# A change to a kernel

A Trainium2 kernel in raw Bass. Each change is traced through the code before it is run; then its result is given, and at the end why.

## The inputs

From the reference program:

~~~python
kernel_name = 'mk_lm_tower_d1_tok_ids1024_r4_c5c45f'
~~~

The reference program's inputs, by name, type and shape:

~~~text
x: int32 [64, 128]
L0_tok_token_table: float32 [12500, 128]
L0_tok_op_table: float32 [10, 128]
L0_tok_var_table: float32 [10, 128]
L0_tok_const_table: float32 [10, 128]
L0_tok_struct_table: float32 [10, 128]
L0_tok_special_table: float32 [12460, 128]
L0_attn_W_qkv: float32 [256, 768]
L0_attn_b_qkv: float32 [768]
L0_attn_W_proj: float32 [256, 256]
L0_attn_b_proj: float32 [256]
L0_ffn_sim_matrix: float32 [256, 16]
L0_ffn_gates: float32 [16]
L0_ffn_q_proj: float32 [16, 256, 128]
L0_ffn_k_proj: float32 [16, 256, 128]
L0_ffn_v_proj: float32 [16, 256, 128]
L0_ffn_o_proj: float32 [16, 128, 256]
~~~

## The kernel

This version passes the check below. Parts that the changes do not touch are left out, as marked.

~~~python
from contextlib import ExitStack
import concourse.bass as bass
from concourse import mybir
F32 = mybir.dt.float32
F32R = mybir.dt.float32r
I32 = mybir.dt.int32
U32 = mybir.dt.uint32
ALU = mybir.AluOpType
ACT = mybir.ActivationFunctionType
AX_X = mybir.AxisListType.X
P = 128
LN_EPS = 1e-5
NORM_EPS = 1e-12
DEN_EPS = 1e-6
MASKED = -1.0e30
P1_STEPS = ["ln1_stats", "ln1_moments", "ln2_stats", "ln2_moments", "roots_in", "roots", "centers", "x1_normed", "x1_turned", "x1_T", "x1_lo", "qk_product", "v_product", "qk_negative", "qk_exp", "v_copied",
            "phi", "phi_q_turned", "kv_product", "phi_q_T", "kv_masked", "attn_sums", "attn_den", "attn_z",
# ... lines 18 to 25 left out
class Tile:
    def __init__(self, c, j=None, turns=None):
        self.c, self.j = c, j
        self.p, self.q = c % 2, c % 4
        self.t = c if j is None else j * 4 + c
        self.half = c // 2 if j is None else j * 2 + c // 2
        self.quarter = c // 4 if j is None else j + c // 4
        self.turns, self.eighth = turns, None
        if turns is not None or j is None:
            self.eighth = c // 8 if j is None else turns + c // 8
    def shift(self, k):
        return Tile(self.c + k, self.j, self.turns)
    @property
    def exists(self):
        return self.j is not None or self.c >= 0
    def inside(self, n):
        return self.j is not None or 0 <= self.c < n
def run(eng, step, first, last, low, high, turn=4):
    for c in range(first, low):
        step(Tile(c))
    with eng.Fori(0, (high + 1 - low) // turn) as j:
        for k in range(turn):
            step(Tile(low + k, j) if turn == 4 else Tile(low + k, j * 2, j))
    for c in range(high + 1, last + 1):
        step(Tile(c))
def build(nc, x_turned, embed, W_qkv, b_qkv, W_proj, b_proj, sim_matrix, gates, q_proj, k_proj, v_proj, o_proj, out):
    T, B = x_turned.shape
    C = embed.shape[1]
# ... lines 54 to 58 left out
    HG = P // D
    G = C // P
    KVW = P + 2
    NUMW = P + HG
    HALF_SCALE = float(HD) ** -0.25
    REGION = (B + 1) * T
    PAIR_TILES = 2 * B + E
    WEIGHTS_FROM, DUMMIES_FROM = 7, 20
    QUAD = 4
    GROUPS = [(t, QUAD) for t in range(0, B - 8, QUAD)] + [(t, 2) for t in range(B - 8, B, 2)]
    N_ROOTS = B + 3
    N_X2, N_RAW = 10, 4
    LAST_STEP = B + 3
    TAIL_STEP = B - 3
    EARLY_TOKENS = B // 2
    EARLY = 2 * EARLY_TOKENS - E
    EARLY_Y = 6
    BIAS_LOW = 32
    OSLOT = E // 2
    POOL_SLOTS = (0, 3, 6)
    DVE_SLOTS = [s for s in range(OSLOT) if s not in POOL_SLOTS]
    N_POOLED = 2 * len(POOL_SLOTS) - 2
    assert T == P and HD == P and C == 2 * P and E == 16 and B == 4 * E and PAIR_TILES % 8 == 0
    assert EARLY <= 2 * EARLY_TOKENS - (E - 1) and EARLY % 24 == 0 and PAIR_TILES - EARLY <= P
    sorted_x = nc.dram_tensor("sorted_x", [E * REGION + E * P, C], F32, kind="Internal").ap()
    sorted_y = nc.dram_tensor("sorted_y", [PAIR_TILES * P, Y], F32, kind="Internal").ap()
    h2_rows = nc.dram_tensor("h2_rows", [B, T, C], F32, kind="Internal").ap()
    with ExitStack() as ctx:
        def sb(name, shape, dt=F32):
            return ctx.enter_context(nc.sbuf_tensor(name, shape, dt))
        def sem(name):
            return ctx.enter_context(nc.semaphore(name))
        def sems(name, n):
            return [sem(f"{name}{i}") for i in range(n)]
        ident = sb("ident", [P, P])
        x1T = sb("x1T", [P, C])
        causal, earlier = x1T[:, 0:P], x1T[:, P:2 * P]
        head_mask = sb("head_mask", [P, P])
        head_of_row = sb("head_of_row", [P, HG])
        ones = sb("ones", [P, P])
        ones_r = sb("ones_r", [P, P], F32R)
        earlier_r = sb("earlier_r", [P, P], F32R)
        ident_r = sb("ident_r", [P, P], F32R)
# ... lines 102 to 108 stand in the diff
        tile_row = sb("tile_row", [P, 1])
        waiter = sb("waiter", [P, 8])
        bias = sb("bias", [P, 3 * C], F32R)
        gate_bias = sb("gate_bias", [P, E])
        gate_tmp = sb("gate_tmp", [P, E])
        ids = sb("ids", [P, B], U32)
        w_attn = sb("w_attn", [P, CH, 3 * C])
        wq = [sb(f"wq_{n}", [P, E, CH, Y], F32R) for n in ("hi", "lo")]
        wo = [sb(f"wo_{n}", [P, E, C], F32R) for n in ("hi", "lo")]
        sim = sb("sim", [P, CH, E])
        sim_sq = sb("sim_sq", [P, CH, E])
        sim_norm = sb("sim_norm", [P, E])
        sim_inv = sb("sim_inv", [P, E])
        simn = sb("simn", [P, CH, E])
        h4 = sb("h4", [P, 4, C])
        h2 = [sb(f"h2_{p}", [P, C]) for p in range(2)]
        stats = sb("stats", [P, 4, 6])
        moments = sb("moments", [P, N_ROOTS, 2, 2])
        roots_in = sb("roots_in", [P, N_ROOTS, 3])
        roots = sb("roots", [P, N_ROOTS, 3])
        centers = sb("centers", [P, N_ROOTS, 2])
        x1 = sb("x1", [P, C])
        x2T = sb("x2T", [P, C])
        qk_neg = sb("qk_neg", [P, 2 * C])
        qk_e = sb("qk_e", [P, 2 * C])
        phi = sb("phi", [P, 2 * C])
        vx = sb("vx", [P, G, KVW])
        pqT = sb("pqT", [P, G, P])
        kvm = sb("kvm", [P, G, NUMW])
        den = sb("den", [P, G, HG])
        zden = sb("zden", [P, G, HG])
        attn = sb("attn", [P, C])
        scaled = sb("scaled", [P, QUAD, E])
        top = sb("top", [P, B, 8])
        top_at = sb("top_at", [P, B, 8], U32)
        energy = sb("energy", [P, QUAD])
        is_one = sb("is_one", [P, QUAD, E])
# ... lines 146 to 164 left out
        before = sb("before", [P, E])
# ... lines 166 to 219 left out
        ps_sums = ps_sumb[:, 0:G * NUMW].rearrange("p (g n) -> p g n", g=G)
        ps_logits = [ps_gate[:, n * QUAD * E:(n + 1) * QUAD * E].rearrange("p (t e) -> p t e", e=E) for n in range(2)]
        ps_rank = ps_sumb[:, G * NUMW:G * NUMW + QUAD * E].rearrange("p (t e) -> p t e", e=E)
        ps_count = ps_sumb[:, G * NUMW + QUAD * E:G * NUMW + QUAD * E + E]
        ps_early = ps_sumb[0:1, G * NUMW + QUAD * E + E:G * NUMW + QUAD * E + E + 2 * EARLY]
# ... lines 225 to 229 left out
        done = {s: sem(s) for s in P1_STEPS + GATE_STEPS + P2_STEPS + DENSE_STEPS + P3_STEPS}
# ... lines 231 to 238 left out
        routed = sem("routed")
        routed_v = sem("routed_v")
        bias_cleared = sem("bias_cleared")
        ids_loaded = sem("ids_loaded")
        inputs_loaded = sem("inputs_loaded")
        attn_loaded = sem("attn_loaded")
        dummies_zeroed = sem("dummies_zeroed")
        ident_ready = sem("ident_ready")
        moments_set = sem("moments_set")
        consts_base = sem("consts_base")
        consts_ready = sem("consts_ready")
        setup_v = sem("setup_v")
        setup_own = sem("setup_own")
        setup_p = sem("setup_p")
        setup_a = sem("setup_a")
        setup_t = sem("setup_t")
        table_v = sem("table_v")
        gate_own = sem("gate_own")
        table_t = sem("table_t")
        tables_ready = sem("tables_ready")
        fill_ready = sem("fill_ready")
        regions_filled = sem("regions_filled")
        pair_loaded = sems("pair_loaded", 8)
        y_stored = sems("y_stored", 4)
        y_stored_early = sems("y_stored_early", EARLY_Y // 2)
        early_v = sem("early_v")
        early_ready = sem("early_ready")
        y_ready = sem("y_ready")
        dense_loaded = sem("dense_loaded")
        dense_product = sem("dense_product")
        dense_added = sem("dense_added")
        dense_stored = sem("dense_stored")
        pairs_placed = sem("pairs_placed")
        y_filled = sem("y_filled")
        pairs_gathered = sems("pairs_gathered", 2)
        h2_loaded = sems("h2_loaded", 2)
        stored = sems("stored", 2)
        o_product = sem("o_product")
# ... lines 277 to 283 stand in the diff
            if g >= 0:
                eng.wait_ge(done[step], g + 1)
        def group_at(last):
            for g, (first, n) in enumerate(GROUPS):
                if first + n - 1 == last:
                    return g
            return None
        def group_of(t):
            return next(g for g, (first, n) in enumerate(GROUPS) if first <= t < first + n)
        def groups_ended(t):
            return sum(first + n - 1 <= t for first, n in GROUPS)
        def scatters_at(step):
            n_late = 2 * (B - 12)
            late = {B - 5: 2, B - 4: 3, B - 3: 3, B - 2: 4, B - 1: 4, B + 1: 4, B + 3: 4}
            if step <= B - 6:
                t = step - 7
                return [(t, n) for n in range(2)] if t >= 0 else []
            from_ = n_late + sum(k for at, k in late.items() if at < step)
            return [(m // 2, m % 2) for m in range(from_, from_ + late.get(step, 0))]
        def rows_before(g):
            return sum(n + 1 for _, n in GROUPS[:g])
        def over_quad(t, n):
            return t[:, :].unsqueeze(1).broadcast_to([P, n, E])
        def over_experts(t, n):
            return t.unsqueeze(2).broadcast_to([P, n, E])
        def weights_at(i):
            n = i - WEIGHTS_FROM
            return [n] if 0 <= n < 3 * E else []
        def o_weight_at(i):
            n = i.c - EARLY - 8
            return 3 * E + n if 0 <= n < E else None
        def scatter_done(eng, t):
            if t >= 0:
                eng.wait_ge(scattered[t % N_X2], 32 * (t // N_X2) + 32)
        def after(eng, step, tile):
            if tile.exists:
                eng.wait_ge(done[step] if isinstance(step, str) else step, tile.t + 1)
# ... lines 321 to 363 left out
        def run1(eng, step, last=TAIL_STEP - 1):
            for c in range(-7, last + 1):
                step(Tile(c))
        def run_early(eng, step, tail):
            for c in range(-2, EARLY):
                tail(c)
                step(Tile(c))
        def run2(eng, step):
            for c in range(EARLY, PAIR_TILES + 1):
                step(Tile(c))
        def run3(eng, step):
            for c in range(-4, B + 1):
                step(Tile(c))
# ... lines 377 to 411 left out
        def weight_lo(dve, n):
            dve.wait_ge(weights_hi, n + 1)
            dve.tensor_tensor(quarter_of((wq[1], wo[1]), n), like(n), quarter_of((wq[0], wo[0]), n).bitcast(F32),
                              ALU.subtract).then_inc(weights_lo, 1)
        block = ctx.enter_context(nc.Block())
        @block.sync
        def _(sp):
# ... lines 419 to 424 left out
            def step1(i):
                if 0 <= i.c - DUMMIES_FROM < E:
                    n = i.c - DUMMIES_FROM
                    if n == 0:
                        sp.wait_ge(consts_ready, N_CONSTS)
                    sp.dma_start(sorted_x[E * REGION + n * P:E * REGION + (n + 1) * P, :], zeros[:, :]
                                 ).then_inc(dummies_zeroed, 16)
                for n in weights_at(i.c):
# ... lines 433 to 459 left out
            after(sp, "h2", Tile(B - 5))
            for c in range(4):
                load_pair(Tile(c))
            step1(Tile(TAIL_STEP - 2))
            step1(Tile(TAIL_STEP - 1))
            after(sp, "kv_product", Tile(B - 1))
            after(sp, "qk_exp", Tile(B - 1))
            for c in range(4, 8):
                load_pair(Tile(c))
            step1(Tile(TAIL_STEP))
            for c in range(EARLY):
# ... lines 471 to 483 left out
                load_pair(Tile(c + 8))
                if c >= 2 and c % 2 == 0:
                    store_pair(Tile(c - 2))
            store_pair(Tile(EARLY - 2))
# ... lines 488 to 525 left out
            def step3(i):
                tile = i.shift(1)
                if tile.inside(B):
                    added_done(sp, tile.shift(-2), DVE_SLOTS[0], 0)
                    sp.dma_start(row_x[:, tile.p, :], h2_rows[tile.t]).then_inc(h2_loaded[tile.p], 16)
                tile = i.shift(-1)
                if tile.inside(B):
                    after(sp, "out_sum", tile)
                    sp.dma_start(out[tile.t], row_x[:, 2 + tile.p, :]).then_inc(stored[tile.p], 16)
            run3(sp, step3)
            for p in range(2):
                sp.wait_ge(stored[p], 16 * (B // 2))
        @block.gpsimd
        def _(pool):
            def offsets(index):
                return bass.IndirectOffsetOnAxis(ap=index, axis=0)
            def gather_rows(tile):
                if tile.inside(B):
                    pool.indirect_dma_start(out=h[tile.c % 8], out_offset=None, in_=embed,
                                            in_offset=offsets(ids[:, tile.c:tile.c + 1])
                                            ).then_inc(rows_gathered[tile.q], 16)
            pool.memset(bias_raw, 0.0).then_inc(bias_cleared, 1)
            pool.memset(ident[:, :], 0.0).then_inc(ident_ready, 1)
            pool.memset(moments[:, :, :, :], 1.0).then_inc(moments_set, 1)
            pool.wait_ge(ident_ready, 1)
            pool.affine_select(out=ident[:, :], in_=ident[:, :], compare_op=ALU.not_equal, fill=1.0, base=0,
                               pattern=[[-1, P]], channel_multiplier=1).then_inc(ident_ready, 1)
            pool.memset(causal, 0.0).then_inc(consts_base, 1)
            pool.memset(head_mask[:, :], 1.0).then_inc(consts_base, 1)
            pool.memset(head_of_row[:, :], 1.0).then_inc(consts_base, 1)
            pool.memset(earlier, 1.0).then_inc(consts_base, 1)
            pool.memset(ones[:, :], 1.0).then_inc(consts_ready, 1)
            pool.memset(minus_half[:, :], -0.5).then_inc(consts_ready, 1)
            pool.wait_ge(ids_loaded, 16)
            gather_rows(Tile(0))
            pool.memset(zeros[:, :], 0.0).then_inc(consts_ready, 1)
            pool.memset(vx[:, :, :], 1.0).then_inc(consts_ready, 1)
# ... lines 563 to 568 stand in the diff
            pool.iota(tile_no[:, :], pattern=[[P, 1]], base=0, channel_multiplier=1,
                      allow_small_or_imprecise_dtypes=True).then_inc(consts_ready, 1)
            pool.iota(tile_row[:, :], pattern=[[P * P, 1]], base=0, channel_multiplier=P,
                      allow_small_or_imprecise_dtypes=True).then_inc(consts_ready, 1)
            pool.iota(region_start[:, :], pattern=[[REGION, E]], base=0, channel_multiplier=0,
                      allow_small_or_imprecise_dtypes=True).then_inc(consts_ready, 1)
            pool.wait_ge(consts_base, 4)
            pool.affine_select(out=causal, in_=causal, compare_op=ALU.is_ge, fill=MASKED, base=0,
                               pattern=[[-1, P]], channel_multiplier=1).then_inc(consts_ready, 1)
            pool.affine_select(out=earlier, in_=earlier, compare_op=ALU.is_ge, fill=0.0, base=-1,
                               pattern=[[1, P]], channel_multiplier=-1).then_inc(consts_ready, 1)
            hm = head_mask[:, :].rearrange("p (h d) -> p h d", d=D)
            pool.affine_select(out=hm, in_=hm, compare_op=ALU.is_ge, fill=0.0, base=0,
                               pattern=[[-D, HG], [0, D]], channel_multiplier=1).then_inc(consts_base, 1)
            pool.affine_select(out=head_of_row[:, :], in_=head_of_row[:, :], compare_op=ALU.is_ge, fill=0.0,
                               base=0, pattern=[[-D, HG]], channel_multiplier=1).then_inc(consts_base, 1)
            pool.wait_ge(consts_base, 6)
            pool.affine_select(out=hm, in_=hm, compare_op=ALU.is_ge, fill=0.0, base=D - 1,
                               pattern=[[D, HG], [0, D]], channel_multiplier=-1).then_inc(consts_ready, 1)
            pool.affine_select(out=head_of_row[:, :], in_=head_of_row[:, :], compare_op=ALU.is_ge, fill=0.0,
                               base=D - 1, pattern=[[D, HG]], channel_multiplier=-1).then_inc(consts_ready, 1)
            pool.wait_ge(consts_ready, N_CONSTS)
            waits_taken = [0]
            def take_wait():
                n = waits_taken[0] % 8
                waits_taken[0] += 1
                pool.tensor_tensor(waiter[:, n:n + 1], ones[:, 0:1], ones[:, 0:1], ALU.add)
            first_gathers = {-5: (1,), -4: (2,), -3: (3, 4)}
            def step1(i):
                row = i.c + 4
                if 0 <= row < N_ROOTS:
                    pool.wait_ge(done["roots_in"], row + 1)
                    pool.tensor_tensor(roots[:, row, :], roots_in[:, row, :], minus_half[:, 0:3], ALU.pow
                                       ).then_inc(done["roots"], 1)
                if i.c == -1:
                    pool.wait_ge(setup_v, 4)
                    pool.tensor_tensor(sim_inv[:, :], sim_norm[:, :], minus_half[:, :], ALU.pow
                                       ).then_inc(setup_p, 1)
                for t in first_gathers.get(i.c, (i.c + 7,) if i.c >= -2 else ()):
                    gather_rows(Tile(t))
# ... lines 609 to 634 left out
            def dense_way():
                def token_tile(t, first):
                    pool.wait_ge(done["dense_moments"], t + 1)
                    pool.tensor_tensor(roots_in[:, 0, 0:1], moments[:, 0, 0, 1:2], eps[:, 0:1], ALU.add
# ... lines 639 to 666 left out
            def step3(i):
                tile = i.shift(4)
                if tile.inside(B):
                    pool.tensor_copy(pair_now[tile.q][:, :],
                                     pair_at[:, bass.ds(tile.t, 1), :].rearrange("p o n -> p (o n)")
                                     ).then_inc(done["pair_picked"], 1)
                    after(pool, "pair_picked", tile)
                    after(pool, "qkv_sum", tile.shift(-2))
                    take_wait()
                    for n in range(2):
                        pool.indirect_dma_start(out=row_y[:, 2 * tile.p + n, :], out_offset=None, in_=sorted_y,
                                                in_offset=offsets(pair_now[tile.q][:, n:n + 1])
                                                ).then_inc(pairs_gathered[tile.p], 16)
                if i.inside(B):
                    for s in POOL_SLOTS:
                        add_part(i, s)
            run3(pool, step3)
        @block.scalar
        def _(act):
            act.dma_start(w_attn[:, :, :], W_qkv.rearrange("(c p) n -> p c n", p=P)).then_inc(attn_loaded, 16)
            act.wait_ge(inputs_loaded, 64)
            act.activation(gate_bias[:, :], gate_tmp[:, :], ACT.Exp, scale=-1.0).then_inc(setup_a, 1)
            act.copy(bias[:, :], bias_raw).then_inc(setup_a, 1)
            act.wait_ge(attn_loaded, 16)
            act.copy(w_attn_s[0], w_attn[:, :, :]).then_inc(setup_a, 1)
            act.wait_ge(consts_ready, N_CONSTS)
            act.copy(earlier_r[:, :], earlier)
            act.copy(ident_r[:, :], ident[:, :])
            act.copy(causal_r[:, :], causal)
            act.copy(ones_r[:, :], ones[:, :]).then_inc(setup_a, 1)
            def second_norm(tile):
                t = tile.c
                scatter_done(act, t - N_X2)
                after(act, "centers", tile.shift(3))
                act.activation(x2[t % N_X2], h2[tile.p][:, :], ACT.Identity, scale=roots[:, t + 3, 1:2],
                               bias=centers[:, t + 3, 1:2]).then_inc(done["x2_normed"], 1)
            def second_turned(tile):
# ... lines 704 to 710 stand in the diff
                    act.activation(qk_neg[:, :], ps_qk[:, :], ACT.Relu, scale=-1.0
                                   ).then_inc(done["qk_negative"], 1)
                    after(act, "qk_negative", tile)
                    after(act, "phi", tile.shift(-1))
                    act.activation(qk_e[:, :], qk_neg[:, :], ACT.Exp, scale=-1.0).then_inc(done["qk_exp"], 1)
                tile = i.shift(4)
                if tile.inside(B):
                    t = tile.c
                    after(act, "x1_turned", tile.shift(-1))
                    after(act, "centers", tile)
                    act.activation(x1[:, :], h[t % 8], ACT.Identity, scale=roots[:, t, 0:1],
                                   bias=centers[:, t, 0:1]).then_inc(done["x1_normed"], 1)
                if i.shift(1).inside(B):
                    second_norm(i.shift(1))
                tile = i.shift(3)
                if tile.inside(B):
                    after(act, "v_product", tile)
                    after(act, "kv_product", tile.shift(-1))
                    act.copy(vx[:, :, 0:P], ps_v[:, 0:C].rearrange("p (g n) -> p g n", g=G)
                             ).then_inc(done["v_copied"], 1)
                tile = i.shift(4)
                if tile.inside(B):
                    after(act, "x1_turned", tile)
                    after(act, "v_product", tile.shift(-1))
                    act.copy(x1T_s[0], ps_x1[:, 0:C]).then_inc(done["x1_T"], 1)
                tile = i.shift(3)
                if tile.inside(B):
                    after(act, "phi_q_turned", tile)
                    after(act, "attn_sums", tile.shift(-1))
                    act.copy(pqT[:, :, :].rearrange("p g t -> p (g t)"), ps_pq[:, 0:C]
                             ).then_inc(done["phi_q_T"], 1)
                if i.shift(1).inside(B):
                    second_turned(i.shift(1))
                for n in weights_at(i.c):
                    weight_hi(act, n)
            run1(act, step1)
            def split_and_copy(i):
                tile = i.shift(2)
                if tile.inside(PAIR_TILES):
                    after(act, "pair_product", tile.shift(-4))
                    after(act, "pair_turned", tile)
                    act.copy(split[tile.q][0][:, :, :].rearrange("p c t -> p (c t)"),
                             ps_turn[tile.p][:, 0:C]).then_inc(done["pair_hi"], 1)
                if i.inside(PAIR_TILES) and i.p:
                    if i.c < EARLY_Y:
                        act.wait_ge(weights_lo, 3 * E)
                    y_landed(act, i)
                    after(act, "pair_copied", i.shift(-1))
                    after(act, "pair_product", i)
# ... lines 760 to 765 stand in the diff
                    second_turned(Tile(B - 2))
                    second_norm(Tile(B - 1))
                if k == 11:
                    second_turned(Tile(B - 1))
            run_early(act, split_and_copy, tail)
            def sorted_way():
                def step2(i):
                    split_and_copy(i)
                    if i.c == EARLY + 1:
                        act.wait_ge(weights_v, 3)
                        act.activation(gates_open[:, :], gap[:, :], ACT.Exp).then_inc(weights_a, 1)
                    if o_weight_at(i) is not None:
                        weight_hi(act, o_weight_at(i))
                run2(act, step2)
            def dense_way():
                act.wait_ge(weights_v, 2)
                act.activation(gates_shifted, gates_shifted, ACT.Exp).then_inc(weights_a, 1)
                for e in range(E):
                    weight_hi(act, 3 * E + e)
                def token_tile(t, first):
                    act.wait_ge(done["dense_turned"], t + 1)
                    act.copy(split[0][0][:, :, :].rearrange("p c t -> p (c t)"), ps_turn[0][:, 0:C]
                             ).then_inc(done["dense_hi"], 1)
                every_tile(act, token_tile)
            branch(act, sorted_way, dense_way)
            def scale_slot(tile, s):
                k = POOL_SLOTS.index(s)
                if k == 0:
                    after(act, "o_weights", tile)
                    added_done(act, tile.shift(-1), DVE_SLOTS[0], 1)
                pooled_done(act, tile.shift(-1), s)
                product_done(act, tile, s)
                part, ps = o_part[k], o_bank(tile, s)
                for j in range(2):
                    e = 2 * s + j
                    act.mul(part[:, j, :], ps[:, j * C:(j + 1) * C], rwo[tile.p][:, e:e + 1]).then_inc(o_scaled, 1)
            def step3(i):
                tile = i.shift(1)
                if tile.inside(B):
                    after(act, "scores_negmax", tile)
                    act.activation(pr[:, :], score, ACT.Exp, bias=sneg[:, 0:1], accum_out=psumm[:, 0:1]
# ... lines 807 to 837 left out
        def _(dve):
# ... lines 839 to 842 left out
            def bias_split():
                dve.wait_ge(setup_a, 2)
                last_row = slice(BIAS_LOW, BIAS_LOW + 1)
                dve.tensor_tensor(bias[last_row, :], bias_raw[last_row, :], bias[last_row, :].bitcast(F32),
# ... lines 847 to 919 left out
            def experts_chosen(g):
# ... lines 921 to 924 left out
                after(dve, "logits_product", Tile(first + n - 1))
# ... lines 926 to 958 left out
                if g:
                    dve.wait_ge(done["earlier_rows"], before - 1)
                    dve.tensor_copy(before_rows[:, 0, :], before_rows[:, GROUPS[g - 1][1], :].bitcast(F32)
                                    ).then_inc(done["earlier_rows"], 1)
                gate_wait(f"is_two {g}")
                dve.tensor_tensor(top_two[:, 0:n, :], is_one[:, 0:n, :], is_two[:, 0:n, :], ALU.add
                                  ).then_inc(gate_own, gate_count("top_two"))
                gate_wait("top_two")
                for t in range(n):
                    if before + t:
                        dve.wait_ge(done["earlier_rows"], before + t)
                    dve.tensor_tensor(before_rows[:, t + 1, :], before_rows[:, t, :].bitcast(F32),
                                      top_two[:, t, :].bitcast(F32), ALU.add).then_inc(done["earlier_rows"], 1)
            def rows_placed(g):
                first, n = GROUPS[g]
                tiles = slice(first, first + n)
                quad_done(dve, "rank_product", g)
                if g == EARLY_GROUP:
                    early_link(dve.tensor_copy(tiles_i[:, :], ps_count))
                if g == EARLY_GROUP + 3:
                    dve.tensor_copy(early_i[0:1, :, :].rearrange("p n t -> p (n t)"), ps_early
                                    ).then_inc(early_ready, 1)
                dve.tensor_tensor(ranks[:, 0:n, :], ps_rank[:, 0:n, :], over_quad(region_start, n), ALU.add
                                  ).then_inc(done["ranks"], 1)
                quad_done(dve, "ranks", g)
                dve.tensor_tensor(picked[:, 0, 0:n, :], ranks[:, 0:n, :], is_one[:, 0:n, :], ALU.mult
                                  ).then_inc(gate_own, gate_count("place_one"))
                dve.tensor_tensor(picked[:, 1, 0:n, :], ranks[:, 0:n, :], is_two[:, 0:n, :], ALU.mult
                                  ).then_inc(gate_own, gate_count("place_two"))
                gate_wait("place_one")
                dve.tensor_reduce(pair_in_x[:, tiles, 0], picked[:, 0, 0:n, :], AX_X, ALU.add)
                gate_wait("place_two")
                dve.tensor_reduce(pair_in_x[:, tiles, 1], picked[:, 1, 0:n, :], AX_X, ALU.add
                                  ).then_inc(gate_own, gate_count("position"))
                gate_wait("position")
                dve.tensor_copy(position_u[:, tiles, :], pair_in_x[:, tiles, :]).then_inc(done["position_index"], 1)
            def centers_formed(row):
# ... lines 996 to 1007 stand in the diff
                                  zden[:, :, :].unsqueeze(3).broadcast_to([P, G, HG, D]), ALU.mult
                                  ).then_inc(done["attn"], 1)
            def residual_added(tile):
                landed_half(dve, h2_stored, tile.shift(-2))
                after(dve, "x2_normed", tile.shift(-2))
                after(dve, "attn", tile)
                dve.tensor_tensor(h2[tile.p][:, :], h[tile.c % 8], attn[:, :], ALU.add).then_inc(done["h2"], 1)
# ... lines 1015 to 1020 stand in the diff
            def root_inputs(row, tile):
                after(dve, "ln1_moments", Tile(min(row, B - 1)))
                after(dve, "ln2_moments", tile)
                dve.tensor_scalar(roots_in[:, row, 0:2], moments[:, row, :, 1], LN_EPS, None, ALU.add)
                dve.tensor_scalar(roots_in[:, row, 2:3], moments[:, row, 1, 1:2], LN_EPS * NORM_EPS / C, None,
                                  ALU.add).then_inc(done["roots_in"], 1)
            def step1(i):
                x1_tile, attn_tile, phi_tile, ln1_tile, stats_tile = [i.shift(n) for n in (4, 2, 3, 5, 6)]
                row = i.c + 4
                if 0 <= row < N_ROOTS:
                    centers_formed(row)
                if i.c == -4:
                    bias_split()
                    dve.wait_ge(consts_ready, N_CONSTS)
                    row_stats(Tile(1), 0)
# ... lines 1036 to 1069 stand in the diff
                for back, piece in ((3, rows_placed), (2, rows_counted), (1, experts_numbered), (0, experts_chosen)):
                    g = group_at(i.c - back)
                    if g is not None:
                        piece(g)
                n = 2 * (i.c - EARLY_TOKENS - 3)
                for k in (n, n + 1):
                    if 0 <= k < N_EARLY_OPS:
                        early_table(k)
                if i.c == -5:
                    attn_weights_split()
                if stats_tile.inside(B) and i.c != -5:
                    row_stats(stats_tile, 1 - i.p)
            run1(dve, step1)
            chain = [0]
            def link(ins):
                chain[0] += 1
                ins.then_inc(table_v, 1)
                dve.wait_ge(table_v, chain[0])
            def final_table(n):
                if n == 0:
                    link(dve.tensor_tensor(next_row[:, :], ps_count, region_start[:, :], ALU.add))
                elif n == 1:
                    dve.tensor_copy(fill_i[:, :], next_row[0:1, :]).then_inc(fill_ready, 1)
                    link(dve.tensor_scalar(tiles_i[:, :], ps_count, float(P - 1), None, ALU.add))
                elif n == 2:
                    link(dve.tensor_reduce(third_max[:, :], top[:, :, 2], AX_X, ALU.max))
                elif n == 3:
                    link(dve.tensor_scalar(tiles_i[:, :], tiles_i[:, :], P.bit_length() - 1, None,
                                           ALU.arith_shift_right))
                elif n == 4:
                    link(dve.tensor_copy(tiles_f[:, :], tiles_i[:, :]))
                elif n == 5:
                    link(dve.tensor_tensor(tiles_f[:, :], tiles_f[:, :], used[:, 0:E], ALU.subtract))
                elif n == 6:
                    link(dve.tensor_tensor_scan(tiles_cum[:, :], ones[:, 0:E], tiles_f[:, :], 0.0, ALU.mult, ALU.add))
                elif n == 7:
                    link(dve.tensor_tensor(used_step[:, :], used_step[:, :], tiles_f[:, :], ALU.subtract))
                elif n == 8:
                    link(dve.tensor_tensor(full[:, 0, :], tiles_cum[:, :], tile_no[:, :].broadcast_to([P, E]),
                                           ALU.is_le))
                elif n == 9:
                    link(dve.tensor_tensor(full[:, 1, :], full[:, 0, :], used_step[:, :], ALU.mult))
                elif n == 10:
                    link(dve.tensor_reduce(n_full[:, :], full[:, :, :], AX_X, ALU.add))
                elif n == 11:
                    link(dve.scalar_tensor_tensor(tab_tmp[:, 0:1], n_full[:, 1:2], float(P), row_base[:, :],
                                                  ALU.mult, ALU.add))
                elif n == 12:
                    link(dve.tensor_scalar(tab[:, 0:1], n_full[:, 0:1], float(E - 1), None, ALU.min))
                elif n == 13:
                    link(dve.scalar_tensor_tensor(tab[:, 1:2], n_full[:, 0:1], float(REGION), tab_tmp[:, 0:1],
                                                  ALU.mult, ALU.add))
                elif n == 14:
                    link(dve.tensor_tensor(before[:, :], tiles_cum[:, :], tiles_f[:, :], ALU.subtract))
                elif n == 15:
                    link(dve.scalar_tensor_tensor(y_shift[:, :, 1], before[:, :], float(P), used_row[:, :],
                                                  ALU.mult, ALU.subtract))
                elif n == 16:
                    flat = y_shift[:, :, :].rearrange("p e n -> p (e n)")
                    link(dve.tensor_tensor(y_step[:, :], flat[:, 1:2 * E], flat[:, 0:2 * E - 1], ALU.subtract))
            N_FINAL_OPS = 17
            def split_and_copy(i):
                tile = i.shift(2)
                if tile.inside(PAIR_TILES):
                    after(dve, "pair_hi", tile)
                    hi, lo = [w[:, :, :].rearrange("p c t -> p (c t)") for w in split[tile.q]]
                    dve.tensor_tensor(lo, ps_turn[tile.p][:, 0:C], hi.bitcast(F32), ALU.subtract
                                      ).then_inc(done["pair_lo"], 1)
                if i.inside(PAIR_TILES) and not i.p:
                    y_landed(dve, i)
                    after(dve, "pair_copied", i.shift(-1))
                    after(dve, "pair_product", i)
                    pair, m = y_slot(i)
                    dve.tensor_copy(pair[:, m, :], ps_y[i.c % len(ps_y)][:, 0:Y]).then_inc(done["pair_copied"], 1)
# ... lines 1144 to 1152 stand in the diff
                    experts_chosen(last_group - 1)
                if k == 4:
                    centers_formed(N_ROOTS - 2)
                if k == 7:
                    centers_formed(N_ROOTS - 1)
                    rows_placed(last_group - 2)
                if k == 8:
                    experts_numbered(last_group - 1)
                if k == 9:
                    rows_counted(last_group - 1)
                if k == 13:
                    rows_placed(last_group - 1)
                if k == 15:
                    experts_chosen(last_group)
                if k == 16:
                    experts_numbered(last_group)
                if k == 17:
                    rows_counted(last_group)
                if k == 21:
                    rows_placed(last_group)
                if k >= 22:
                    for n in (2 * (k - 22), 2 * (k - 22) + 1):
                        if n < N_FINAL_OPS:
                            final_table(n)
                if k == 34:
                    dve.wait_ge(table_t, 2)
                    link(dve.tensor_reduce(flag_f[:, :], ps_tables[:, 0:P], AX_X, ALU.max))
                    link(dve.tensor_scalar(flag_i[:, :], flag_f[:, :], 0.0, None, ALU.is_gt))
                    link(dve.tensor_copy(tab_i[0:1, :, :].rearrange("p n t -> p (n t)"), ps_tables[:, P:3 * P]))
                    dve.sem_inc(tables_ready, 1)
            run_early(dve, split_and_copy, tail)
            def routing_part(n):
                buf = (routing[:, :, :], wide[1])[n // 2 % 2]
                numbers = expert_no[:, :].unsqueeze(1).broadcast_to([P, B, E])
                dve.wait_ge(weights_v, 8 + n)
                if n == 4:
                    dve.tensor_tensor(routing[:, :, :], routing[:, :, :], wide[1], ALU.add).then_inc(routed, 1)
# ... lines 1190 to 1219 left out
            def sorted_way():
                def step2(i):
# ... lines 1222 to 1227 left out
                    if o_weight_at(i) is not None:
                        weight_lo(dve, o_weight_at(i))
                run2(dve, step2)
            def dense_way():
                for t in range(B - N_X2, B):
                    scatter_done(dve, t)
                for c in range(EARLY, EARLY + 8):
                    pair_landed(dve, Tile(c))
# ... lines 1236 to 1260 left out
                for e in range(E):
                    weight_lo(dve, 3 * E + e)
# ... lines 1263 to 1358 left out
        def _(pe):
# ... lines 1360 to 1372 left out
            pe.wait_ge(consts_ready, N_CONSTS)
# ... lines 1374 to 1378 left out
            def attn_product(tile, ps, lo, hi, name):
                pe.matmul(ps[:, 0:hi - lo], ones_r[:, :], bias[:, lo:hi], start=True, stop=False)
# ... lines 1381 to 1386 left out
            def rank(g):
                first, n = GROUPS[g]
                pe.wait_ge(done["earlier_rows"], rows_before(g + 1) - 1)
                after(pe, "attn", Tile(min(first + n + 3, B - 1)))
# ... lines 1391 to 1401 left out
            def sums(tile):
# ... lines 1403 to 1406 left out
                for g in range(G):
                    last = pe.matmul(ps_sums[:, g, :], pqT[:, g, :], kvm[:, g, :], start=True, stop=True)
                last.then_inc(done["attn_sums"], 1)
# ... lines 1410 to 1467 left out
            last_tile = Tile(B - 1)
# ... lines 1469 to 1490 left out
            def tail(k):
                if k == 1:
                    sums(last_tile)
                    logits(Tile(B - 3))
                if k == 5:
                    rank(len(GROUPS) - 3)
                if k == 7:
                    second_turn(Tile(B - 2))
                if k == 10:
                    logits(Tile(B - 2))
# ... lines 1501 to 1602 left out
~~~

## The check

Each version is built for the chip and then run in the instruction-level simulator with its race detector on. The run must end, and the outputs must be finite and agree with the reference within bounds. A version can fail by a data race, a semaphore race, a deadlock, NaN or inf, wrong values, a read of memory that it has not written, or a refusal by the build. The simulator fills memory that was never written with NaN and refuses most reads of bytes that still belong to an earlier tile.

## Change 1, to the kernel above

~~~diff
--- before.py
+++ after.py
@@ -102,7 +102,7 @@
         causal_r = sb("causal_r", [P, P], F32R)
         zeros = sb("zeros", [P, C])
         minus_half = sb("minus_half", [P, E])
-        eps = sb("eps", [P, 3])
+        eps = sb("eps", [P, 4])
         expert_no = sb("expert_no", [P, E])
         region_start = sb("region_start", [P, E])
         tile_no = sb("tile_no", [P, 1])
@@ -277,7 +277,7 @@
         o_scaled = sem("o_scaled")
         o_pooled = sem("o_pooled")
         o_added = sem("o_added")
-        N_CONSTS = 16
+        N_CONSTS = 17
         EARLY_GROUP = EARLY_TOKENS // QUAD - 1
         N_EARLY_OPS = 17
         def quad_done(eng, step, g):
@@ -563,6 +563,7 @@
             pool.memset(used[:, E:E + 1], 0.0).then_inc(consts_ready, 1)
             pool.memset(eps[:, 0:2], LN_EPS).then_inc(consts_ready, 1)
             pool.memset(eps[:, 2:3], NORM_EPS).then_inc(consts_ready, 1)
+            pool.memset(eps[:, 3:4], DEN_EPS).then_inc(consts_ready, 1)
             pool.memset(before_rows[:, :, :].bitcast(F32), 0.0).then_inc(consts_ready, 1)
             pool.iota(expert_no[:, :], pattern=[[1, E]], base=0, channel_multiplier=0,
                       allow_small_or_imprecise_dtypes=True).then_inc(consts_ready, 1)
@@ -704,7 +705,14 @@
                 after(act, "x2_turned", tile)
                 after(act, "logits_product", tile.shift(-1))
                 act.copy(x2T[:, :], ps_x2[:, 0:C]).then_inc(done["x2_T"], 1)
+            def denominators(tile):
+                after(act, "attn_sums", tile)
+                after(act, "attn_z", tile.shift(-1))
+                act.activation(den[:, :, :], ps_sums[:, :, P:NUMW], ACT.Identity, bias=eps[:, 3:4]
+                               ).then_inc(done["attn_den"], 1)
             def step1(i):
+                if i.shift(2).inside(B):
+                    denominators(i.shift(2))
                 tile = i.shift(3)
                 if tile.inside(B):
                     after(act, "qk_product", tile)
@@ -760,6 +768,8 @@
                     pair, m = y_slot(i)
                     act.copy(pair[:, m, :], ps_y[i.c % len(ps_y)][:, 0:Y]).then_inc(done["pair_copied"], 1)
             def tail(k):
+                if k == 1:
+                    denominators(Tile(B - 1))
                 if k == 5:
                     second_norm(Tile(B - 2))
                 if k == 8:
@@ -996,12 +1006,10 @@
                 dve.wait_ge(done["roots"], row + 1)
                 dve.scalar_tensor_tensor(centers[:, row, :], moments[:, row, :, 0], -1.0, roots[:, row, 0:2],
                                          ALU.mult, ALU.mult).then_inc(done["centers"], 1)
-            def attention_formed(tile):
-                after(dve, "attn_sums", tile)
-                dve.tensor_scalar(den[:, :, :], ps_sums[:, :, P:NUMW], DEN_EPS, None, ALU.add
-                                  ).then_inc(done["attn_den"], 1)
+            def attention_inverses(tile):
                 after(dve, "attn_den", tile)
                 dve.reciprocal(zden[:, :, :], den[:, :, :]).then_inc(done["attn_z"], 1)
+            def attention_formed(tile):
                 after(dve, "attn_z", tile)
                 dve.tensor_tensor(attn[:, :].rearrange("p (g h d) -> p g h d", g=G, d=D),
                                   ps_sums[:, :, 0:P].rearrange("p g (h d) -> p g h d", d=D),
@@ -1015,6 +1023,7 @@
             def second_stats(tile):
                 after(dve, "h2", tile)
                 dve.bn_stats(stats[:, 2 * tile.p + 1, :], h2[tile.p][:, :]).then_inc(done["ln2_stats"], 1)
+            def second_moments(tile):
                 after(dve, "ln2_stats", tile)
                 dve.bn_aggr(moments[:, tile.c + 3, 1, :], stats[:, 2 * tile.p + 1, :]
                             ).then_inc(done["ln2_moments"], 1)
@@ -1036,34 +1045,39 @@
                     gates_formed()
                 if i.c == 0:
                     gate_columns_scaled()
-                for n in weights_at(i.c - 1):
-                    weight_lo(dve, n)
                 if phi_tile.inside(B):
                     after(dve, "kv_product", phi_tile.shift(-1))
                     after(dve, "qk_exp", phi_tile)
                     dve.scalar_tensor_tensor(phi[:, :], ps_qk[:, :], 0.0, qk_e[:, :], ALU.max, ALU.add
                                              ).then_inc(done["phi"], 1)
                 if attn_tile.inside(B):
-                    attention_formed(attn_tile)
+                    attention_inverses(attn_tile)
                 if x1_tile.inside(B):
                     after(dve, "x1_T", x1_tile)
                     dve.tensor_tensor(x1T_s[1], ps_x1[:, 0:C], x1T_s[0].bitcast(F32), ALU.subtract
                                       ).then_inc(done["x1_lo"], 1)
+                if attn_tile.inside(B):
+                    attention_formed(attn_tile)
                 if ln1_tile.inside(B):
                     after(dve, "ln1_stats", ln1_tile)
                     dve.bn_aggr(moments[:, ln1_tile.c, 0, :], stats[:, 2 * i.p, :]).then_inc(done["ln1_moments"], 1)
-                if attn_tile.inside(B):
-                    residual_added(attn_tile)
                 if phi_tile.inside(B):
                     after(dve, "attn_sums", phi_tile.shift(-1))
                     after(dve, "kv_product", phi_tile)
                     dve.tensor_tensor(kvm[:, :, 0:P], ps_kv[:, :, 0:P],
                                       head_mask[:, :].unsqueeze(1).broadcast_to([P, G, P]), ALU.mult)
+                if attn_tile.inside(B):
+                    residual_added(attn_tile)
+                if phi_tile.inside(B):
                     dve.tensor_tensor(kvm[:, :, P:NUMW], ps_kv[:, :, P:P + 1].broadcast_to([P, G, HG]),
                                       head_of_row[:, :].unsqueeze(1).broadcast_to([P, G, HG]), ALU.mult
                                       ).then_inc(done["kv_masked"], 1)
                 if attn_tile.inside(B):
                     second_stats(attn_tile)
+                for n in weights_at(i.c - 1):
+                    weight_lo(dve, n)
+                if attn_tile.inside(B):
+                    second_moments(attn_tile)
                 row = i.c + 5
                 if 0 <= row < N_ROOTS:
                     root_inputs(row, attn_tile)
@@ -1144,9 +1158,11 @@
             last_group = len(GROUPS) - 1
             def tail(k):
                 if k == 2:
+                    attention_inverses(Tile(B - 1))
                     attention_formed(Tile(B - 1))
                     residual_added(Tile(B - 1))
                     second_stats(Tile(B - 1))
+                    second_moments(Tile(B - 1))
                     root_inputs(N_ROOTS - 1, Tile(B - 1))
                 if k == 3:
                     rows_counted(last_group - 2)
~~~

### Trace

1. The hunks in order.
 - `eps` grows from [P, 3] to [P, 4].
 - `N_CONSTS` goes from 16 to 17.
 - GpSimd gains a memset of `eps[:, 3:4]`, with an increment of `consts_ready`.
 - ScalarE gains `denominators(tile)`: it reads `ps_sums[:, :, P:NUMW]` (the `ps_sumb` tensor), writes `den`, increments `attn_den`. It is called first in `step1` for tile c+2, and in `tail(1)` for B-1.
 - VectorE loses its `den` write. `attention_formed` splits into `attention_inverses` (reciprocal, `attn_z`) and the multiply (`attn`).
 - `second_stats` loses `bn_aggr` to `second_moments`.
 - VectorE `step1` is reordered: `weight_lo` moves late, `x1_lo` moves ahead of the multiply, the first `kvm` write moves ahead of `residual_added`, the second stays behind it.
 - VectorE `tail(2)` makes the five calls.

2. Does `consts_ready` reach 17? The increments printed before the change: `ones`, `minus_half`, `zeros`, `vx`, `used`, two `eps`, `before_rows`, `expert_no`, `tile_no`, `tile_row`, `region_start`, `causal`, `earlier`, `hm` last, `head_of_row` last. That is 16, and the new one makes 17. ScalarE runs `act.wait_ge(consts_ready, N_CONSTS)` before `run1`, so `eps[:, 3:4]` is written before its first read as bias.

3. Is the new activation legal? ScalarE may read PSUM, and the output is fp32 SBUF. Input and output are both [P, G, HG]; the bias is a [P, 1] fp32 operand. With the default scale, Identity gives sums + DEN_EPS, the old value. The Trainium skill's ScalarE page says identity-like cheap functions are filler in every table set, so Exp next to it brings no wrong table. Growth is 4 bytes per partition; no sum is needed.

4. Trip counts. `run1` covers c = -7 .. TAIL_STEP-1 = 60 with B = 64. `denominators` runs first at c = -2 (tile 0), at c = 30 for tile 32, and at c = 60 for tile 62; `tail(1)` gives 63. So `attn_den` is incremented once per tile, 64 times. VectorE's inverses cover 0..62 in `step1` and 63 in `tail(2)`. Equal.

5. Are `den` and `zden` ordered? `den` for t is written after `attn_z` reaches t, that is, after the reciprocal of t-1 read it. The reciprocal waits `after(dve, "attn_den", tile)`. The multiply waits `attn_z`, its own engine's semaphore, so the read-after-write is held. `zden` is overwritten at t+1 by the reciprocal, after VectorE has passed the wait of `residual_added` for `attn` of t, which the multiply of t posts.

6. The multiply no longer names `attn_sums`. It waits `attn_z`, which follows `attn_den`, which ScalarE posts after `after(act, "attn_sums", tile)`. The chain from the TensorE write to the VectorE read is complete.

7. Can ScalarE's new read meet another engine in the `ps_sumb` bank? `ps_rank`, `ps_count` and `ps_early` lie in the same tensor, and the Trainium skill's PSUM page says even two reads by different engines on one bank and quadrant collide. VectorE reads them in `rows_placed(g)` at step s = first+n+2, after the multiply for tile s+2 in that step, so after ScalarE's read of s+2. ScalarE's next read, for s+3, needs `sums(s+3)`. That TensorE write already had to be ordered after the VectorE `ps_rank` read in this bank; the waits at lines 1403-1406 are left out. Any such order also puts ScalarE's read behind VectorE's. For g = 14 (tiles 56, 57), s = 60: the multiply is tile 62 and the next sums is 63 in `tail(1)`, the same pattern.

8. TensorE's `rank(g)` writes that bank. It waits `after(pe, "attn", Tile(min(first + n + 3, B - 1)))`, tile s+1, and `attn` now implies ScalarE's read of that tile is complete. A later sums could not stand before rank without already colliding with VectorE's multiply read. From `rows_placed(last_group - 2)` at k = 7 on, all reads follow tile 63's multiply. `final_table` reads `ps_count` only from k = 22.

9. Can ScalarE block at the head of `step1`? Step i waits for `attn_sums` of i+2. Its inputs are `phi_q_T(i+2)` from ScalarE step i-1 and `kv_masked(i+2)` from VectorE step i-1. Neither needs ScalarE step i. The danger is TensorE having in its queue, ahead of `sums(i+2)`, something that needs ScalarE step i, such as the turn of `x1_normed(i+4)`. TensorE's step body is left out, so this stays open on the page; the printed dependencies give no cycle.

10. Does moving `x1_lo` ahead of the multiply close a loop? `attn(i+2)` now follows `x1_T(i+4)`, which needs `x1_turned(i+4)` and `v_product(i+3)`. A TensorE wait on `attn(i+2)` ahead of those would be a cycle. `rank` is one such wait: tile s+1 belongs to VectorE step s-1. But `rank` also waits for `earlier_rows` of its group, posted by `rows_counted` at the end of that same step s-1, after `x1_lo` in both versions. So no new demand arises there. `sums(i+3)` likewise needs `kv_masked(i+3)`, posted after `x1_lo` already.

11. The split `kvm` writes: the first waits `attn_sums(i+2)` and `kv_product(i+3)`; the second, on disjoint columns, carries `kv_masked`. VectorE is FIFO, so the increment still follows both. Between them `residual_added(i+2)` waits `attn(i+2)`, `x2_normed(i)` from ScalarE step i-1, and the store of tile i. None of these needs `kv_masked(i+3)` by a printed line.

12. `weight_lo` in its later place waits `weights_hi` for n of step i-1, posted at the end of ScalarE step i-1. A load that waits for `weights_lo` could now sit behind `residual_added`'s wait on `h2_stored`; the SP order (lines 433-459) is left out. `second_moments` waits `ln2_stats` and precedes `root_inputs`, which waits `ln2_moments`. `stats` slots are reused two tiles later on the same engine.

13. The tail. ScalarE's `tail(1)` waits for `sums(last_tile)` in TensorE's `tail(1)`. Its inputs come from step 60: `kv_masked(63)`, `phi_q_T(63)`, `attn(62)`. ScalarE has by then issued `pair_hi` up to tile 2, and VectorE `pair_lo` follows it; `pair_product(0)` needs only tile 0. VectorE's `tail(2)` follows its step 1, which needs `pair_hi(3)` from ScalarE's step 1, after `denominators`. That order has no loop.

14. Weighing: every new buffer access is ordered by a printed wait, except that ScalarE's read of `ps_sums`, ahead of the next `sums` and behind VectorE's `ps_rank` read, rests on the TensorE waits at lines 1403-1406, which are left out. The riskiest is ScalarE's read of the `ps_sumb` bank beside VectorE's `rows_placed`, closed by `after(act, "attn_sums", tile)` together with the multiply preceding the rank reads. What remains is a deadlock through unseen TensorE or SP order. The forecast is a pass.

Verdict before the run: it passes the check (chance of passing: 82 in 100).

### Result

The version passed the check.

## Why change 1 passed

A near version deadlocked:

~~~text
DeadlockException: Deadlock detected!
simulate(): machine quiescent with 11 timeline(s) still parked — deadlock:
  Core 0: DVE waits for an instruction of its own.
  The program has branches, so an instruction said to be still to come may never run.
  Core 0: DVE is stuck at I-9091 (TensorTensor, kernel.py:1022): attn (Sem124) is 0 and must be >= 1. DVE I-11744 (TensorTensor, kernel.py:1014) would add 1, but comes 1565 instructions after this wait, on the same engine.
[cut]
~~~

From that version to this one:

~~~diff
--- before.py
+++ after.py
@@ -1057,4 +1057,6 @@
                     dve.tensor_tensor(x1T_s[1], ps_x1[:, 0:C], x1T_s[0].bitcast(F32), ALU.subtract
                                       ).then_inc(done["x1_lo"], 1)
+                if attn_tile.inside(B):
+                    attention_formed(attn_tile)
                 if ln1_tile.inside(B):
                     after(dve, "ln1_stats", ln1_tile)
~~~

The change moves the add of the old `attention_formed` to ScalarE's `denominators` and splits the rest into `attention_inverses` and a multiply that keeps the old name. In VectorE's `step1` the inverses take the old call's place, and the multiply needs a second call, below `x1_lo` and above `residual_added(attn_tile)`. `residual_added` waits `after(dve, "attn", tile)`, and only the multiply increments `attn`, on the same engine. The rule comes from the code and the message: VectorE's wait for its own semaphore can be met only by an increment earlier in its own stream.

The near version lacks just that second call, and the hunk adds it. The first `residual_added`, tile 0 at c = -2, then waits for `attn` >= 1 while `attn` is 0. The message shows this: I-9091 is stuck, and I-11744, 1565 instructions later on the same engine, would add 1. That is most likely the call `attention_formed(Tile(B - 1))` in `tail(2)`.

With the call, c = -2 .. 60 posts tiles 0 to 62 and the tail posts 63, each before its own `residual_added`. The kernel before the change was protected because one `attention_formed(attn_tile)` did all three operations above `residual_added`. The new ScalarE read of `ps_sums` is ordered by `after(act, "attn_sums", tile)`, and `attn_z` makes the multiply follow it.

The trace in hindsight. The forecast was right. One count in step 1 is off, without effect on the verdict: VectorE's `tail(2)` makes six calls, not five, with `root_inputs` the sixth. Steps 5, 6 and 10 to 13 decided it: the chain `attn_sums`, `attn_den`, `attn_z`, `attn` is followed and no printed cycle is found. Step 4 counts `attn_den` and the inverses but not the `attn` increments, and step 11 names the `attn(i+2)` wait without quoting the relocated call that feeds it, which is the near version's fault. Steps 7, 8, 9, 12 and 13 rest in part on left-out TensorE and SP lines. The pass settles, for the simulator, the doubts about `denominators` at the head of `step1` and the later `weight_lo`; a chip was not run.

To carry over. When a helper on one engine is split and its pieces are moved, check that every piece is still called in the loop as well as the tail, and that each self-wait comes after the call that increments its semaphore.
